# A change to a kernel

A Trainium2 kernel in Tile. Each change is traced through the code before it is run; then its result is given, and at the end why.

## The inputs

From the reference program:

~~~python
kernel_name = 'mk_seq_preln_d1_jaxref_r4_ae8c2d'
_drawn_inputs = setup_inputs
def setup_inputs(seed: int=0):
    np.random.seed(seed)
    _w = jnp.asarray
    def _L0_attn_setup():
        import jax, jax.numpy as jnp
        import numpy as np
        B, N, DIM, H = (2, 512, 256, 16)
        DH = DIM // H
        SCALE = DH ** (-0.5)
        def _rotary_emb(n, d, dtype):
            inv_freq = 1.0 / 10000.0 ** (jnp.arange(0, d, 2, dtype=jnp.float32) / d)
            freqs = jnp.outer(jnp.arange(n, dtype=jnp.float32), inv_freq)
            return jnp.concatenate([freqs, freqs], axis=-1).astype(dtype)
        def _rotate_half(x):
            x1, x2 = jnp.split(x, 2, axis=-1)
            return jnp.concatenate([-x2, x1], axis=-1)
        def _apply_rotary(freqs, t):
            return t * jnp.cos(freqs) + _rotate_half(t) * jnp.sin(freqs)
        key = jax.random.key(seed)
        ks = jax.random.split(key, 4)
        x = jax.random.normal(ks[0], (B, N, DIM), dtype=jnp.float32)
        Wq = jax.random.normal(ks[1], (DIM, DIM), dtype=jnp.float32) * DIM ** (-0.5)
        Wkv = jax.random.normal(ks[2], (DIM, DIM), dtype=jnp.float32) * DIM ** (-0.5)
        Wout = jax.random.normal(ks[3], (DIM, DIM), dtype=jnp.float32) * DIM ** (-0.5)
        bout = jnp.zeros((DIM,), dtype=jnp.float32)
        return {'x': x, 'Wq': Wq, 'Wkv': Wkv, 'Wout': Wout, 'bout': bout}
    _L0_attn_in = _L0_attn_setup()
    def _L0_ffn_setup():
        import jax, jax.numpy as jnp
        import numpy as np
        B, S, D = (4, 1024, 256)
        DD = 4 * D
        N_EXPERTS = 8
        CAPACITY = 1.0
        LN_EPS = 1e-05
        key = jax.random.key(seed)
        ks = jax.random.split(key, 8)
        s1 = 1.0 / np.sqrt(D)
        s2 = 1.0 / np.sqrt(DD)
        return {'x': jax.random.normal(ks[0], (B, S, D), jnp.float32), 'gate_w': jax.random.normal(ks[1], (N_EXPERTS, D), jnp.float32) * 0.02, 'ln_w': jnp.ones((D,), jnp.float32), 'ln_b': jnp.zeros((D,), jnp.float32), 'fc1s': jax.random.normal(ks[2], (N_EXPERTS, DD, D), jnp.float32) * s1, 'b1s': jax.random.normal(ks[3], (N_EXPERTS, DD), jnp.float32) * s1, 'fc2s': jax.random.normal(ks[4], (N_EXPERTS, D, DD), jnp.float32) * s2, 'b2s': jax.random.normal(ks[5], (N_EXPERTS, D), jnp.float32) * s2}
    _L0_ffn_in = _L0_ffn_setup()
    _d = {'L0_attn_x': _L0_attn_in['x'], 'L0_attn_Wq': _L0_attn_in['Wq'], 'L0_attn_Wkv': _L0_attn_in['Wkv'], 'L0_attn_Wout': _L0_attn_in['Wout'], 'L0_attn_bout': _L0_attn_in['bout'], 'L0_ffn_gate_w': _L0_ffn_in['gate_w'], 'L0_ffn_ln_w': _L0_ffn_in['ln_w'], 'L0_ffn_ln_b': _L0_ffn_in['ln_b'], 'L0_ffn_fc1s': _L0_ffn_in['fc1s'], 'L0_ffn_b1s': _L0_ffn_in['b1s'], 'L0_ffn_fc2s': _L0_ffn_in['fc2s'], 'L0_ffn_b2s': _L0_ffn_in['b2s']}
    _x0 = _d['L0_attn_x']
    _d['L0_attn_x'] = jax.random.normal(jax.random.fold_in(jax.random.key(seed), 1), (8, 1024, 256), dtype=_x0.dtype)
    del _x0
    return _d
def setup_inputs(seed=0):
    import zlib
    import numpy as np
    out = dict(_drawn_inputs(seed))
    spreads = {'L0_attn_bout': (0.0, 0.1), 'L0_ffn_ln_w': (1.0, 0.6), 'L0_ffn_ln_b': (0.0, 0.8)}
    factors = {'L0_ffn_b1s': 8.0, 'L0_ffn_b2s': 8.0}
    for name, (base, spread) in spreads.items():
        noise = np.random.default_rng([zlib.crc32(name.encode()), seed]).standard_normal(out[name].shape)
        drawn = base * np.exp(spread * noise) if base else spread * noise
        out[name] = jnp.asarray(drawn.astype(out[name].dtype))
    for name, factor in factors.items():
        out[name] = (out[name] * factor).astype(out[name].dtype)
    return out
~~~

## The kernel

This version passes the check below. Parts that the changes do not touch are left out, as marked.

~~~python
from contextlib import ExitStack
import concourse.bass as bass
import concourse.tile as tile
from concourse import mybir
from concourse.masks import make_identity
from concourse._compat import with_exitstack
F32 = mybir.dt.float32
F32R = mybir.dt.float32r
BF16 = mybir.dt.bfloat16
I32 = mybir.dt.int32
AF = mybir.ActivationFunctionType
ALU = mybir.AluOpType
AX = mybir.AxisListType
PSUM = bass.MemoryType.PSUM
DRAM = bass.MemoryType.DRAM
P = 128
H = 16
DH = 16
HS = 32
EPS = 1e-5
@with_exitstack
def preln_attention_moe_kernel(
# ... lines 23 to 25 left out
    wq: bass.AP,
    wkv: bass.AP,
    wout: bass.AP,
    bout: bass.AP,
    gate_t: bass.AP,
# ... lines 31 to 36 left out
    cos_t: bass.AP,
    sin_t: bass.AP,
    out: bass.AP,
):
    nc = tc.nc
    B, N, D = x.shape
    E = gate_t.shape[1]
    FF = fc1_t.shape[2]
    T = N // P
    DC = D // P
    FC = FF // P
    NT = B * T
    K = B * N // E
    KT = K // P
    ROW = D + E
    NG = H // 4
    QW = 512
    assert DC == 2 and T == 8 and N == 2 * QW and K % (4 * P) == 0 and KT <= 8
    const = ctx.enter_context(tc.tile_pool(name="const", bufs=1))
    dram = ctx.enter_context(tc.tile_pool(name="scratch", bufs=1, space=DRAM))
    rows_d = dram.tile([B * N, ROW], F32, name="rows_d")
    out_rows = out.rearrange("b n d -> (b n) d")
    ident = const.tile([P, P], F32, name="ident")
    make_identity(nc, ident)
    mhalf = const.tile([P, T], F32, name="mhalf")
    nc.gpsimd.memset(mhalf, -0.5)
    scores = const.tile([P, E, NT], F32, name="scores")
    with ExitStack() as actx:
        wts = actx.enter_context(tc.tile_pool(name="wts", bufs=1))
        side = actx.enter_context(tc.tile_pool(name="side", bufs=2))
        one = actx.enter_context(tc.tile_pool(name="one", bufs=1))
        kq = actx.enter_context(tc.tile_pool(name="kq", bufs=3))
# ... lines 69 to 164 stand in the diff
                            pp,
                            lhsT=xnT[:, c, j * P : (j + 1) * P],
                            rhs=wqkv[:, c].rearrange("p a d -> p (a d)"),
# ... lines 168 to 216 stand in the diff
            for pair in range(2):
                d0 = DH * (4 * g + 2 * pair)
                nc.sync.dma_start(
                    k.bitcast(F32)[:, pair, :],
                    halves[b][1][d0 : d0 + 2 * DH].rearrange("d j n -> (d j) n"),
                )
            grp[i] = {"k": k, "q": []}
        def load_queries(i, hf):
            b, g = divmod(i, NG)
            q = kq.tile([P, 2, QW], F32R, tag="q", name=f"q_{i}_{hf}", bufs=4)
            for pair in range(2):
                d0 = DH * (4 * g + 2 * pair)
                nc.sync.dma_start(
                    q.bitcast(F32)[:, pair, :],
                    halves[b][0][hf, d0 : d0 + 2 * DH].rearrange("d j n -> (d j) n"),
                )
            grp[i]["q"].append(q)
        def row_max(i, step, h):
            t, kh = divmod(step, 2)
            k, q = grp[i]["k"], grp[i]["q"][t // T2]
            if step % T == 0 and h == 0:
                grp[i]["nm"] = small.tile([P, 2, 4, T2], F32, tag="nm", name="nm")
            pt = ps_m.tile([P, QW], F32, tag="m", name="ps_x")
            r, j = 64 * (h % 2), t % T2
            nc.tensor.matmul(
                pt,
                lhsT=q[r : r + 64, h // 2, j * P : (j + 1) * P],
                rhs=k[r : r + 64, h // 2, kh * QW : (kh + 1) * QW],
                start=True,
                stop=True,
            )
            nc.vector.tensor_reduce(
                grp[i]["nm"][:, kh, h, j : j + 1], pt, AX.X, ALU.max, negate=True
            )
        def lay_max(i, hf):
            nm = grp[i]["nm"]
# ... lines 253 to 264 stand in the diff
                parts.bitcast(F32).rearrange("p h s t -> p (h s t)"),
                ident,
# ... lines 267 to 273 stand in the diff
                    nc.sync.dma_start(
# ... lines 275 to 296 stand in the diff
                pt.rearrange("p h q -> p (h q)"),
# ... lines 298 to 330 stand in the diff
            nc.vector.tensor_tensor(
                dst.rearrange("p t (h d) -> p t h d", h=4),
                pt[:, :, :, 0:DH],
# ... lines 334 to 354 stand in the diff
                    for c in range(DC):
                        nc.tensor.matmul(
                            po[:, j, :],
                            lhsT=aoT[:, c, t * P : (t + 1) * P],
                            rhs=wo[:, c, :],
                            start=(c == 0),
                            stop=(c == DC - 1),
# ... lines 362 to 392 stand in the diff
            nc.vector.tensor_tensor(
# ... lines 394 to 400 stand in the diff
            nc.vector.reciprocal(rs, sm)
            sc = rows[:, :, D:ROW]
            nc.vector.tensor_tensor(sc, z, rs.unsqueeze(2).to_broadcast([P, T2, E]), ALU.mult)
            t0 = b * T + hf * T2
            nc.gpsimd.tensor_copy(scores[:, :, t0 : t0 + T2].rearrange("p e t -> p t e"), sc)
# ... lines 406 to 478 stand in the diff
    act = ctx.enter_context(tc.tile_pool(name="act", bufs=2))
    hot = ctx.enter_context(tc.tile_pool(name="hot", bufs=2))
    weights = {}
    def load_weights(e):
        w1 = wpool.tile([P, DC, FF], F32, tag="w1", name=f"w1_{e}")
        nc.sync.dma_start(w1, fc1_t[e].rearrange("(c p) f -> p c f", p=P))
        w2 = wpool.tile([P, FC, D], F32, tag="w2", name=f"w2_{e}")
        nc.sync.dma_start(w2, fc2_t[e].rearrange("(c p) d -> p c d", p=P))
        weights[e] = (w1, w2)
    load_weights(0)
    lnw = sel.tile([P, DC], F32, name="lnw")
    nc.scalar.dma_start(lnw, ln_w)
    lnb = sel.tile([P, DC], F32, name="lnb")
    nc.scalar.dma_start(lnb, ln_b)
    b1 = sel.tile([P, E * FC], F32, name="b1")
    nc.scalar.dma_start(b1, b1_t)
    b2b = sel.tile([P, E, D], F32, name="b2b")
    nc.scalar.dma_start(
        b2b.rearrange("p e d -> p (e d)"),
        b2.rearrange("e d -> (e d)").unsqueeze(0).to_broadcast([P, E * D]),
    )
    ones = sel.tile([P, P], F32, name="ones")
    nc.gpsimd.memset(ones, 1.0)
    earlier = sel.tile([P, P], F32, name="earlier")
    nc.gpsimd.affine_select(
        out=earlier, in_=ones, compare_op=ALU.is_gt, fill=0.0, base=0,
        pattern=[[1, P]], channel_multiplier=-1,
    )
    carry = sel.tile([P, 2 * E, NT], F32, name="carry")
    nc.gpsimd.memset(carry, 1.0)
    nc.gpsimd.memset(carry[:, :, 0:1], 0.0)
# ... lines 510 to 515 left out
    part = sel.tile([P, 1], F32, name="part")
    nc.vector.tensor_copy(part, part_i)
    with tc.tile_pool(name="ps_sel", bufs=2, space=PSUM) as ps_sel:
        thr = sel.tile([P, E], I32, name="thr")
        nc.vector.memset(thr, 0)
        for bit in range(29, -1, -1):
            cand = it.tile([P, E], I32, tag="cand", name="cand")
            nc.vector.tensor_scalar(cand, thr, 1 << bit, None, ALU.bitwise_or)
            ge = it.tile([P, E, NT], F32, tag="ge", name="ge")
            nc.vector.tensor_tensor(
                ge, scores, cand.bitcast(F32).unsqueeze(2).to_broadcast([P, E, NT]), ALU.is_ge
            )
            cnt = it.tile([P, E], F32, tag="cnt", name="cnt")
            nc.vector.tensor_reduce(cnt, ge, AX.X, ALU.add)
            tot = ps_sel.tile([P, E], F32, tag="tot", name="tot")
            nc.tensor.matmul(tot, lhsT=ones, rhs=cnt, start=True, stop=True)
            keep = it.tile([P, E], I32, tag="keep", name="keep")
            nc.vector.tensor_scalar(
                keep, tot, float(K) - 0.5, float(1 << bit), ALU.is_ge, ALU.mult
            )
            nc.vector.tensor_tensor(thr, thr, keep, ALU.bitwise_or)
        above = sel.tile([P, 2, E, NT], F32, name="above")
        thr_b = thr.bitcast(F32).unsqueeze(2).to_broadcast([P, E, NT])
        nc.vector.tensor_tensor(above[:, 0], scores, thr_b, ALU.is_gt)
        nc.vector.tensor_tensor(above[:, 1], scores, thr_b, ALU.is_equal)
        per_tile = ps_sel.tile([P, 2, E * NT], F32, tag="cum", name="per_tile")
        in_tile = ps_sel.tile([P, 2, E * NT], F32, tag="cum", name="in_tile")
        for s in range(2):
            src = above[:, s].rearrange("p e t -> p (e t)")
            nc.tensor.matmul(per_tile[:, s, :], lhsT=ones, rhs=src, start=True, stop=True)
            nc.tensor.matmul(in_tile[:, s, :], lhsT=earlier, rhs=src, start=True, stop=True)
        pertile = sel.tile([P, 2 * E, NT], F32, name="pertile")
        nc.scalar.copy(
            pertile.rearrange("p r t -> p (r t)"), per_tile.rearrange("p s c -> p (s c)")
        )
        upto = sel.tile([P, 2 * E, NT], F32, name="upto")
        nc.vector.tensor_tensor_scan(
# ... lines 553 to 556 left out
            ALU.mult,
            ALU.add,
        )
        rank = sel.tile([P, 2 * E, NT], F32, name="rank")
        nc.vector.tensor_tensor(rank, upto, pertile, ALU.subtract)
        rank_f = rank.rearrange("p r t -> p (r t)")
        nc.vector.tensor_tensor(
            rank_f, in_tile.rearrange("p s c -> p (s c)"), rank_f, ALU.add
        )
    n_above = upto[:, 0:E, NT - 1 : NT].to_broadcast([P, E, NT])
    tie_rank = sel.tile([P, E, NT], F32, name="tie_rank")
    nc.vector.tensor_tensor(tie_rank, rank[:, E : 2 * E, :], n_above, ALU.add)
    in_k = sel.tile([P, E, NT], F32, name="in_k")
    nc.vector.tensor_scalar(in_k, tie_rank, float(K) - 0.5, None, ALU.is_lt)
    nc.vector.tensor_tensor(above[:, 1], above[:, 1], in_k, ALU.mult)
    FAR = 64.0 * P
    place = sel.tile([P, E, NT], F32, name="place")
    nc.vector.tensor_scalar(place, rank[:, 0:E, :], FAR, None, ALU.subtract)
    nc.vector.tensor_tensor(place, place, above[:, 0], ALU.mult)
    nc.vector.tensor_scalar(tie_rank, tie_rank, FAR, None, ALU.subtract)
    nc.vector.tensor_tensor(tie_rank, tie_rank, above[:, 1], ALU.mult)
    nc.vector.tensor_tensor(place, place, tie_rank, ALU.add)
    place_i = sel.tile([P, E, NT], I32, name="place_i")
    nc.vector.tensor_scalar(place_i, place, FAR, None, ALU.add)
    part_of = sel.tile([P, 2, E, NT], I32, name="part_of")
    nc.vector.tensor_scalar(part_of[:, 0], place_i, 127, None, ALU.bitwise_and)
    nc.vector.tensor_scalar(part_of[:, 1], place_i, 7, None, ALU.logical_shift_right)
    split = sel.tile([P, 2, E, NT], BF16, name="split")
    nc.vector.tensor_copy(split, part_of)
    ps_t = ctx.enter_context(tc.tile_pool(name="ps_t", bufs=1, space=PSUM))
    ps_h = ctx.enter_context(tc.tile_pool(name="ps_h", bufs=3, space=PSUM))
    ps_o = ctx.enter_context(tc.tile_pool(name="ps_o", bufs=2, space=PSUM))
    ps_i = ctx.enter_context(tc.tile_pool(name="ps_i", bufs=1, space=PSUM))
    def token_list(e):
        low = hot.tile([P, NT, P], BF16, tag="low", name=f"low_{e}")
        nc.vector.tensor_tensor(
            low,
            split[:, 0, e, :].unsqueeze(2).to_broadcast([P, NT, P]),
            lane.unsqueeze(1).to_broadcast([P, NT, P]),
# ... lines 596 to 598 left out
        nc.vector.tensor_tensor(
            high,
            split[:, 1, e, :].unsqueeze(2).to_broadcast([P, NT, KT]),
            lane[:, 0:KT].unsqueeze(1).to_broadcast([P, NT, KT]),
# ... lines 603 to 605 left out
        nc.vector.tensor_scalar(ids[:, :, 0, :], high, part, None, ALU.mult)
        nc.vector.tensor_tensor(
            ids[:, :, 1, :],
            high,
            lane[:, 0:NT].unsqueeze(2).to_broadcast([P, NT, KT]),
            ALU.mult,
# ... lines 612 to 622 left out
        nc.vector.tensor_scalar(base, pi[:, 1, :], float(P), None, ALU.mult)
        idx = it.tile([P, KT], I32, tag="idx", name=f"idx_{e}", bufs=3)
        nc.vector.tensor_tensor(idx, pi[:, 0, :], base, ALU.add)
        return idx
    def gather(e, idx, half):
        g = act.tile([P, 4, ROW], F32, tag="g", name=f"g_{e}_{half}")
        for j in range(4):
            t = 4 * half + j
# ... lines 631 to 637 left out
    def expert(e, idx, half, g):
        w1, w2 = weights[e]
        pt = ps_t.tile([P, DC, 4, P], F32, tag="pt", name="ps_y")
        for c in range(DC):
            for j in range(4):
                nc.tensor.transpose(pt[:, c, j, :], g[:, j, c * P : (c + 1) * P], ident)
        yT = act.tile([P, DC, 512], F32, tag="yT", name=f"yT_{e}_{half}")
        for c in range(DC):
            nc.vector.tensor_scalar(
                yT[:, c, :],
                pt[:, c].rearrange("p j q -> p (j q)"),
                lnw[:, c : c + 1],
                lnb[:, c : c + 1],
                ALU.mult,
                ALU.add,
            )
        hT = act.tile([P, FC, 512], F32, tag="hT", name=f"hT_{e}_{half}")
        for f in range(FC):
            ph = ps_h.tile([P, 512], F32, tag="ph", name="ps_h")
            for c in range(DC):
                nc.tensor.matmul(
# ... lines 659 to 662 left out
                    stop=(c == DC - 1),
# ... lines 664 to 667 left out
        for j in range(4):
            t = 4 * half + j
            po = ps_o.tile([P, D], F32, tag="po", name="ps_o")
# ... lines 671 to 678 left out
            o = act.tile([P, D], F32, tag="o", name="o", bufs=4)
            nc.vector.tensor_tensor(o, po, b2b[:, e, :], ALU.add)
            nc.vector.tensor_scalar(o, o, g[:, j, D + e : D + e + 1], None, ALU.mult)
            nc.gpsimd.indirect_dma_start(
# ... lines 683 to 686 left out
                compute_op=ALU.add,
            )
    n_half = KT // 4
    jobs = [(e, half) for e in range(E) for half in range(n_half)]
    lists = {0: token_list(0)}
    gathered = gather(0, lists[0], 0)
    for n, (e, half) in enumerate(jobs):
        if half == 0 and e + 1 < E:
            load_weights(e + 1)
            lists[e + 1] = token_list(e + 1)
        now = gathered
# ... lines 698 to 700 left out
        expert(e, lists[e], half, now)
def _rotary_tables(n, d):
# ... lines 703 to 706 left out
    cos, sin = np.cos(freq).astype(np.float32), np.sin(freq).astype(np.float32)
    return cos, np.concatenate([-sin, sin], axis=1)
def kernel(**inputs):
    import numpy as np
    import concourse.bacc as bacc
    from concourse.bass_utils import run_bass_kernel_spmd
# ... lines 713 to 716 left out
    cos, sin = _rotary_tables(x.shape[1], DH)
    arrays = {
        "x": x,
        "wq": a["L0_attn_Wq"],
        "wkv": a["L0_attn_Wkv"],
        "wout": a["L0_attn_Wout"],
        "bout": a["L0_attn_bout"].reshape(1, d),
        "gate_t": a["L0_ffn_gate_w"].T,
        "ln_w": a["L0_ffn_ln_w"].reshape(d // P, P).T,
# ... lines 726 to 735 left out
    args = [
        nc.dram_tensor(k, v.shape, mybir.dt.from_np(v.dtype), kind="ExternalInput").ap()
        for k, v in arrays.items()
    ]
    args.append(nc.dram_tensor("out_0", x.shape, F32, kind="ExternalOutput").ap())
# ... lines 741 to 744 left out
~~~

## The check

Each version is built for the chip and then run in the instruction-level simulator with its race detector on. The run must end, and the outputs must be finite and agree with the reference within bounds. A version can fail by a data race, a semaphore race, a deadlock, NaN or inf, wrong values, a read of memory that it has not written, or a refusal by the build. The simulator fills memory that was never written with NaN and refuses most reads of bytes that still belong to an earlier tile. Tile gives a tile its slot at its first write; tiles of one tag take their slots in the order in which the code first writes them, while other ready work may be reordered; a deadlock over slots is found when the kernel is built.

## Change 1, to the kernel above

~~~diff
--- before.py
+++ after.py
@@ -69,96 +69,157 @@
         prob = actx.enter_context(tc.tile_pool(name="prob", bufs=6))
         small = actx.enter_context(tc.tile_pool(name="small", bufs=2))
         ps_e = actx.enter_context(tc.tile_pool(name="ps_e", bufs=2, space=PSUM))
-        ps_m = actx.enter_context(tc.tile_pool(name="ps_m", bufs=3, space=PSUM))
-        ps_av = actx.enter_context(tc.tile_pool(name="ps_av", bufs=1, space=PSUM))
+        ps_m = actx.enter_context(tc.tile_pool(name="ps_m", bufs=4, space=PSUM))
         actx.enter_context(tc.manual_schedule())
         T2 = T // 2
+        LEAD = 13
+        xt_first = side.tile([P, T2, D], F32, tag="x", name="x_0_0")
+        nc.sync.dma_start(xt_first, x[0, 0:QW, :].rearrange("(t p) d -> p t d", p=P))
         wqkv = wts.tile([P, DC, 2, D], F32, name="wqkv")
-        nc.sync.dma_start(wqkv[:, :, 0, :], wq.rearrange("(c p) d -> p c d", p=P))
-        nc.sync.dma_start(wqkv[:, :, 1, :], wkv.rearrange("(c p) d -> p c d", p=P))
+        nc.scalar.dma_start(wqkv[:, :, 0, :], wq.rearrange("(c p) d -> p c d", p=P))
+        nc.scalar.dma_start(wqkv[:, :, 1, :], wkv.rearrange("(c p) d -> p c d", p=P))
         cos = wts.tile([P, T, DH // 2], F32, name="cos")
-        nc.scalar.dma_start(cos, cos_t.rearrange("(t p) d -> p t d", p=P))
+        nc.sync.dma_start(cos, cos_t.rearrange("(t p) d -> p t d", p=P))
         sin = wts.tile([P, T, 2, DH // 2], F32, name="sin")
-        nc.scalar.dma_start(
+        nc.sync.dma_start(
             sin.rearrange("p t a d -> p t (a d)"), sin_t.rearrange("(t p) d -> p t d", p=P)
         )
         wo = wts.tile([P, DC, D], F32, name="wo")
-        nc.scalar.dma_start(wo, wout.rearrange("(c p) d -> p c d", p=P))
-        gate = wts.tile([P, DC, E], F32, name="gate")
-        nc.scalar.dma_start(gate, gate_t.rearrange("(c p) e -> p c e", p=P))
+        gate = wts.tile([P, DC, HS], F32, name="gate")
         bo = wts.tile([P, D], F32, name="bo")
-        nc.scalar.dma_start(bo, bout.to_broadcast([P, D]))
         VS = DH + 1
         v_bufs = []
         for i in range(2):
             t_ = wts.tile([P, T, H * VS + HS - VS], F32, name=f"v{i}")
-            nc.gpsimd.memset(t_, 1.0)
+            (nc.vector if i == 0 else nc.gpsimd).memset(t_, 1.0)
             v_bufs.append(t_)
         blank = wts.tile([P, 2, QW], F32, name="blank")
-        nc.gpsimd.memset(blank, 0.0)
+        nc.vector.memset(blank, 0.0)
         top_bufs = []
         for i in range(2):
             t_ = wts.tile([P, 2, QW], F32R, name=f"top{i}")
-            nc.gpsimd.tensor_copy(t_, blank)
+            nc.vector.tensor_copy(t_, blank)
             top_bufs.append(t_)
         ones_f = wts.tile([P, P], F32, name="ones_f")
-        nc.gpsimd.memset(ones_f, 1.0)
+        nc.vector.memset(ones_f, 1.0)
         ones_r = wts.tile([P, P], F32R, name="ones_r")
-        nc.gpsimd.tensor_copy(ones_r, ones_f)
+        nc.vector.tensor_copy(ones_r, ones_f)
+        def load_late_weights():
+            nc.sync.dma_start(wo, wout.rearrange("(c p) d -> p c d", p=P))
+            nc.gpsimd.memset(gate, 0.0)
+            nc.sync.dma_start(gate[:, :, 0:E], gate_t.rearrange("(c p) e -> p c e", p=P))
+            nc.sync.dma_start(bo, bout.to_broadcast([P, D]))
         halves, outs, grp = {}, {}, {}
+        class Task:
+            def __init__(self, gen, after=None):
+                self.gen, self.after, self.ready, self.kind = gen, after, -(10**6), "s"
+            def advance(self, now):
+                got = next(self.gen, None)
+                if got is None:
+                    self.kind = None
+                    if self.after is not None:
+                        self.after()
+                elif isinstance(got, int):
+                    self.ready, self.kind = now + got, "s"
+                else:
+                    self.kind = got
         def row_stats(src, tag):
             mv = small.tile([P, T2, 2], F32, tag=f"mv_{tag}", name=f"mv_{tag}")
             for t in range(T2):
+                if t % 2 == 0:
+                    yield "s"
                 st = small.tile([P, nc.vector.BN_STATS_DIM], F32, tag="bnst", name="bnst", bufs=4)
                 nc.vector.bn_stats(st, src[:, t, :])
                 nc.vector.bn_aggr(mv[:, t, :], st)
-                if t % 2 == 1:
-                    yield
             ve = small.tile([P, T2], F32, tag=f"ve_{tag}", name=f"ve_{tag}")
             nc.gpsimd.tensor_scalar(ve, mv[:, :, 1], EPS, None, ALU.add)
             rstd = small.tile([P, T2], F32, tag=f"rs_{tag}", name=f"rs_{tag}")
             nc.gpsimd.tensor_tensor(rstd, ve, mhalf[:, 0:T2], ALU.pow)
             return mv, rstd
-        def scaled(dst, src, stats):
+        def scaled(eng, dst, src, stats):
             mv, rstd = stats
             for t in range(T2):
-                nc.gpsimd.tensor_scalar(
+                eng.tensor_scalar(
                     dst[:, t, :], src[:, t, :], mv[:, t, 0:1], rstd[:, t : t + 1],
                     ALU.subtract, ALU.mult,
                 )
-        def transposed(dst, src):
+        def transposed(src):
             pt = ps_m.tile([P, QW], F32, tag="m", name="ps_t")
             for t in range(T2):
                 nc.tensor.transpose(pt[:, t * P : (t + 1) * P], src(t), ident)
-            nc.scalar.copy(dst, pt)
+            return pt
+        def rotate(b, t, pp, qk):
+            hd = DH // 2
+            first = b == 0
+            eng = nc.vector if first else nc.gpsimd
+            if first:
+                pe = side.tile([P, 2 * D], F32, tag="pe", name="pe")
+                raw = pp
+            else:
+                pe = side.tile([P, 2 * D], F32, tag="pe", name="pe")
+                nc.scalar.copy(pe, pp)
+                raw = pe
+            v4 = raw.rearrange("p (h a d) -> p h a d", a=2, d=hd)
+            u = side.tile([P, 2 * H, DH], F32, tag="u", name="u")
+            for a in range(2):
+                s3 = sin[:, t, a, :].unsqueeze(1).to_broadcast([P, 2 * H, hd])
+                eng.tensor_tensor(u[:, :, a * hd : (a + 1) * hd], v4[:, :, 1 - a, :], s3, ALU.mult)
+            c4 = cos[:, t, :].unsqueeze(1).unsqueeze(1).to_broadcast([P, 2 * H, 2, hd])
+            eng.tensor_tensor(pe.rearrange("p (h a d) -> p h a d", a=2, d=hd), v4, c4, ALU.mult)
+            nc.gpsimd.tensor_tensor(
+                qk.rearrange("p a d -> p (a d)"), pe, u.rearrange("p h d -> p (h d)"), ALU.add
+            )
+            kd = v_bufs[b % 2][:, t, 0 : H * VS].rearrange("p (h d) -> p h d", d=VS)[:, :, 0:DH]
+            nc.gpsimd.tensor_copy(kd, qk[:, 1, :].rearrange("p (h d) -> p h d", d=DH))
+        def split_halves(b, hf, c, s, pt):
+            q_d, k_d = halves[b]
+            hi = side.tile([P, QW], F32R, tag="hi", name="hi")
+            lo = side.tile([P, QW], F32R, tag="lo", name="lo")
+            if b == 0:
+                nc.scalar.copy(hi, pt)
+                nc.vector.tensor_tensor(lo, pt, hi.bitcast(F32), ALU.subtract)
+            else:
+                full = side.tile([P, QW], F32, tag="full", name="full")
+                nc.scalar.copy(full, pt)
+                nc.gpsimd.tensor_copy(hi, full)
+                nc.gpsimd.tensor_tensor(lo, full, hi.bitcast(F32), ALU.subtract)
+            rows = slice(c * P, (c + 1) * P)
+            for part, src_t in enumerate((hi, lo)):
+                if s == 0:
+                    dst = q_d[hf, rows, 2 * part : 2 * part + 2, :]
+                else:
+                    dst = k_d[rows, part::2, hf * QW : (hf + 1) * QW]
+                nc.sync.dma_start(dst, src_t.bitcast(F32).unsqueeze(1).to_broadcast([P, 2, QW]))
+        def load_x(b, hf):
+            xt = side.tile([P, T2, D], F32, tag="x", name=f"x_{b}_{hf}")
+            nc.sync.dma_start(
+                xt, x[b, hf * QW : (hf + 1) * QW, :].rearrange("(t p) d -> p t d", p=P)
+            )
+            return xt
         def prologue(b):
-            vt = v_bufs[b % 2]
             q_d = dram.tile([2, D, 4, QW], F32, tag="q_d", name=f"q_d{b}", bufs=2)
             k_d = dram.tile([D, 4, N], F32, tag="k_d", name=f"k_d{b}", bufs=2)
             halves[b] = (q_d, k_d)
-            xts = []
+            if b == 0:
+                xts = [xt_first, load_x(b, 1)]
+            else:
+                xts = [load_x(b, hf) for hf in range(2)]
+                yield 2
+            qks = []
             for hf in range(2):
-                xt = side.tile([P, T2, D], F32, tag="x", name=f"x_{b}_{hf}")
-                nc.sync.dma_start(
-                    xt, x[b, hf * QW : (hf + 1) * QW, :].rearrange("(t p) d -> p t d", p=P)
-                )
-                xts.append(xt)
-                if hf == 0:
-                    yield
-                    yield
-                xt = xts[hf]
-                stats = yield from row_stats(xt, "a")
-                xn = side.tile([P, T2, D], F32, tag="n", name=f"xn_{b}_{hf}")
-                scaled(xn, xt, stats)
-                yield
-                yield
-                xnT = side.tile([P, DC, QW], F32, tag="T", name=f"xnT_{b}_{hf}")
+                stats = yield from row_stats(xts[hf], "a")
+                xn = one.tile([P, T2, D], F32, tag="n", name=f"xn_{b}_{hf}")
+                scaled(nc.vector if b == 0 else nc.gpsimd, xn, xts[hf], stats)
+                yield 3
+                yield "x"
+                xnT = one.tile([P, DC, QW], F32, tag="T", name=f"xnT_{b}_{hf}")
                 for c in range(DC):
-                    transposed(xnT[:, c, :], lambda t: xn[:, t, c * P : (c + 1) * P])
-                    yield
-                qk = one.tile([P, T2, 2, D], F32, tag="qk", name=f"qk_{b}_{hf}")
+                    pt = transposed(lambda t: xn[:, t, c * P : (c + 1) * P])
+                    nc.scalar.copy(xnT[:, c, :], pt)
+                qk = side.tile([P, T2, 2, D], F32, tag="qk", name=f"qk_{b}_{hf}")
+                qks.append(qk)
                 for j in range(T2):
-                    t = T2 * hf + j
+                    yield "x"
                     pp = ps_m.tile([P, QW], F32, tag="m", name="ps_p")
                     for c in range(DC):
                         nc.tensor.matmul(
@@ -168,49 +229,15 @@
                             start=(c == 0),
                             stop=(c == DC - 1),
                         )
-                    pe = side.tile([P, 2 * D], F32, tag="pe", name="pe")
-                    nc.scalar.copy(pe, pp)
-                    hd = DH // 2
-                    v4 = pe.rearrange("p (h a d) -> p h a d", a=2, d=hd)
-                    u = side.tile([P, 2 * H, DH], F32, tag="u", name="u")
-                    for a in range(2):
-                        s3 = sin[:, t, a, :].unsqueeze(1).to_broadcast([P, 2 * H, hd])
-                        nc.gpsimd.tensor_tensor(
-                            u[:, :, a * hd : (a + 1) * hd], v4[:, :, 1 - a, :], s3, ALU.mult
-                        )
-                    c4 = cos[:, t, :].unsqueeze(1).unsqueeze(1).to_broadcast([P, 2 * H, 2, hd])
-                    nc.gpsimd.tensor_tensor(v4, v4, c4, ALU.mult)
-                    nc.gpsimd.tensor_tensor(
-                        qk[:, j].rearrange("p a d -> p (a d)"),
-                        pe,
-                        u.rearrange("p h d -> p (h d)"),
-                        ALU.add,
-                    )
-                    kd = vt[:, t, 0 : H * VS].rearrange("p (h d) -> p h d", d=VS)[:, :, 0:DH]
-                    nc.gpsimd.tensor_copy(kd, qk[:, j, 1, :].rearrange("p (h d) -> p h d", d=DH))
-                    yield
-                yield
-                yield
+                    rotate(b, T2 * hf + j, pp, qk[:, j])
+            for hf in range(2):
+                if hf == 1:
+                    yield 2
                 for c in range(DC):
+                    yield "x"
                     for s in range(2):
-                        full = side.tile([P, QW], F32, tag="full", name="full")
-                        transposed(full, lambda j: qk[:, j, s, c * P : (c + 1) * P])
-                        hi = side.tile([P, QW], F32R, tag="hi", name="hi")
-                        nc.gpsimd.tensor_copy(hi, full)
-                        lo = side.tile([P, QW], F32R, tag="lo", name="lo")
-                        nc.gpsimd.tensor_tensor(lo, full, hi.bitcast(F32), ALU.subtract)
-                        rows = slice(c * P, (c + 1) * P)
-                        for part, src_t in enumerate((hi, lo)):
-                            if s == 0:
-                                dst = q_d[hf, rows, 2 * part : 2 * part + 2, :]
-                            else:
-                                dst = k_d[rows, part::2, hf * QW : (hf + 1) * QW]
-                            nc.sync.dma_start(
-                                dst,
-                                src_t.bitcast(F32).unsqueeze(1).to_broadcast([P, 2, QW]),
-                            )
-                        yield
-            outs[b] = side.tile([P, T, D], F32, tag="ao", name=f"ao_{b}")
+                        pt = transposed(lambda j: qks[hf][:, j, s, c * P : (c + 1) * P])
+                        split_halves(b, hf, c, s, pt)
         def load_keys(i):
             b, g = divmod(i, NG)
             k = kq.tile([P, 2, N], F32R, tag="k", name=f"k_{i}")
@@ -253,12 +280,11 @@
             both = small.tile([P, 4, T2], F32, tag="both", name="both")
             nc.vector.tensor_tensor(both, nm[:, 0], nm[:, 1], ALU.min)
             parts = small.tile([P, 4, 2, T2], F32R, tag="parts", name="parts")
-            nc.gpsimd.tensor_copy(parts[:, :, 0, :], both)
-            nc.gpsimd.tensor_tensor(
+            nc.vector.tensor_copy(parts[:, :, 0, :], both)
+            nc.vector.tensor_tensor(
                 parts[:, :, 1, :], both, parts[:, :, 0, :].bitcast(F32), ALU.subtract
             )
-            yield
-            yield
+            yield "y"
             pt = ps_m.tile([P, QW], F32, tag="m", name="ps_l")
             nc.tensor.transpose(
                 pt[0 : 8 * T2, 0:P],
@@ -267,7 +293,7 @@
             )
             rows = small.tile([8 * T2, P], F32, tag="mrows", name="mrows")
             nc.scalar.copy(rows, pt[0 : 8 * T2, 0:P])
-            top = top_bufs[(2 * i + hf) % 2]
+            top = top_bufs[hf]
             for h in range(4):
                 for part in range(2):
                     r = 64 * (h % 2) + part
@@ -275,22 +301,31 @@
                         top.bitcast(F32)[r : r + 1, h // 2, :],
                         rows[T2 * (2 * h + part) : T2 * (2 * h + part + 1), :],
                     )
-        def score_exp(i, half, kt, pair):
+        def score_pass(i, half, kt, h, last, pt):
             k, q = grp[i]["k"], grp[i]["q"][half]
-            top = top_bufs[half]
+            r, pair = 64 * (h % 2), h // 2
+            nc.tensor.matmul(
+                pt[:, h % 2, :],
+                lhsT=ones_r[r : r + 64, :]
+                if last
+                else k[r : r + 64, pair, kt * P : (kt + 1) * P],
+                rhs=(top_bufs[half] if last else q)[r : r + 64, pair, :],
+                start=not last,
+                stop=last,
+            )
+        def step_pair(pair, max_job, exp_job):
+            e0, e1 = 2 * pair, 2 * pair + 1
+            if exp_job is None:
+                for h in (e0, e1):
+                    row_max(*max_job, h)
+                return None
             pt = ps_e.tile([P, 2, QW], F32, tag="e", name="ps_s")
-            for first in (True, False):
-                for a in range(2):
-                    r = 64 * a
-                    nc.tensor.matmul(
-                        pt[:, a, :],
-                        lhsT=k[r : r + 64, pair, kt * P : (kt + 1) * P]
-                        if first
-                        else ones_r[r : r + 64, :],
-                        rhs=q[r : r + 64, pair, :] if first else top[r : r + 64, pair, :],
-                        start=first,
-                        stop=not first,
-                    )
+            if max_job is not None:
+                row_max(*max_job, e0)
+            score_pass(*exp_job, e1, False, pt)
+            score_pass(*exp_job, e0, False, pt)
+            score_pass(*exp_job, e1, True, pt)
+            score_pass(*exp_job, e0, True, pt)
             e = prob.tile([P, 2, QW], F32, tag="e", name="e")
             nc.scalar.activation(
                 e.rearrange("p h q -> p (h q)"),
@@ -298,33 +333,43 @@
                 AF.Exp,
                 scale=DH**-0.5,
             )
+            if max_job is not None:
+                row_max(*max_job, e1)
             return e
-        def weigh_values(i, half, kt, es):
+        def weigh_values(i, half, chunk):
             b, g = divmod(i, NG)
-            if kt == 0:
-                grp[i]["av"] = ps_av.tile([P, QW], F32, tag="av", name="ps_av")
-            pa = grp[i]["av"]
-            for h in range(4):
-                c = VS * (4 * g + h)
-                nc.tensor.matmul(
-                    pa[HS * h : HS * (h + 1), :],
-                    lhsT=v_bufs[b % 2][:, kt, c : c + HS],
-                    rhs=es[h // 2][:, h % 2, :],
-                    start=(kt == 0),
-                    stop=(kt == T - 1),
-                )
-            if kt == T - 1:
-                urgent.append(divide(i, half, pa))
-        def divide(i, half, pa):
+            pa = ps_m.tile([P, QW], F32, tag="m", name="ps_av")
+            for n, (kt, es) in enumerate(chunk):
+                for h in range(4):
+                    c = VS * (4 * g + h)
+                    nc.tensor.matmul(
+                        pa[HS * h : HS * (h + 1), :],
+                        lhsT=v_bufs[b % 2][:, kt, c : c + HS],
+                        rhs=es[h // 2][:, h % 2, :],
+                        start=(n == 0),
+                        stop=(n == len(chunk) - 1),
+                    )
+            if chunk[0][0] == 0:
+                grp[i]["av"] = small.tile([P, QW], F32, tag="av", name="av")
+                nc.scalar.copy(grp[i]["av"], pa)
+            else:
+                av = grp[i]["av"]
+                part = small.tile([P, QW], F32, tag="avp", name="avp", bufs=3)
+                nc.scalar.copy(part, pa)
+                nc.gpsimd.tensor_tensor(av, av, part, ALU.add)
+                if chunk[-1][0] == T - 1:
+                    urgent.append(Task(divide(i, half, av)))
+        def divide(i, half, av):
             b, g = divmod(i, NG)
-            av = small.tile([P, QW], F32, tag="av_sb", name="av_sb")
-            nc.scalar.copy(av, pa)
-            yield
+            yield 2
+            yield "x"
             pt = ps_m.tile([P, T2, 4, HS], F32, tag="m", name="ps_d")
             for t in range(T2):
                 nc.tensor.transpose(
                     pt[:, t].rearrange("p h d -> p (h d)"), av[:, t * P : (t + 1) * P], ident
                 )
+            if b not in outs:
+                outs[b] = side.tile([P, T, D], F32, tag="ao", name=f"ao_{b}")
             rden = small.tile([P, T2, 4, 1], F32, tag="rden", name="rden")
             nc.vector.reciprocal(rden, pt[:, :, :, DH : DH + 1])
             dst = outs[b][:, T2 * half : T2 * (half + 1), 4 * g * DH : 4 * (g + 1) * DH]
@@ -334,21 +379,23 @@
                 rden.to_broadcast([P, T2, 4, DH]),
                 ALU.mult,
             )
+            finished[(i, half)] = True
+        finished = {}
         def epilogue(b, hf):
             ao = outs[b]
             tok = slice(hf * QW, (hf + 1) * QW)
-            xt = side.tile([P, T2, D], F32, tag="x", name=f"xr_{b}_{hf}")
+            xt = one.tile([P, T2, D], F32, tag="xr", name=f"xr_{b}_{hf}")
             nc.sync.dma_start(xt, x[b, tok, :].rearrange("(t p) d -> p t d", p=P))
             nc.gpsimd.tensor_tensor(
                 xt, xt, bo.unsqueeze(1).to_broadcast([P, T2, D]), ALU.add
             )
-            aoT = side.tile([P, DC, QW], F32, tag="T", name=f"aoT_{b}_{hf}")
+            yield "x"
+            aoT = one.tile([P, DC, QW], F32, tag="aoT", name=f"aoT_{b}_{hf}")
             for c in range(DC):
-                transposed(
-                    aoT[:, c, :], lambda t: ao[:, T2 * hf + t, c * P : (c + 1) * P]
-                )
-                yield
+                pt = transposed(lambda t: ao[:, T2 * hf + t, c * P : (c + 1) * P])
+                nc.scalar.copy(aoT[:, c, :], pt)
             for t2 in range(T2 // 2):
+                yield "x"
                 po = ps_m.tile([P, 2, D], F32, tag="m", name="ps_o")
                 for j in range(2):
                     t = 2 * t2 + j
@@ -362,31 +409,37 @@
                         )
                 sl = xt[:, 2 * t2 : 2 * t2 + 2, :]
                 nc.vector.tensor_tensor(sl, po, sl, ALU.add)
-                yield
             stats = yield from row_stats(xt, "b")
-            xf = side.tile([P, T2, D], F32, tag="n", name=f"xf_{b}_{hf}")
-            scaled(xf, xt, stats)
+            xf = one.tile([P, T2, D], F32, tag="xf", name=f"xf_{b}_{hf}")
+            scaled(nc.gpsimd, xf, xt, stats)
             nc.gpsimd.tensor_tensor(xt, xt, xf, ALU.add)
             nc.sync.dma_start(out[b, tok, :].rearrange("(t p) d -> p t d", p=P), xt)
-            yield
-            yield
+            yield 2
             stats = yield from row_stats(xf, "c")
             rows = side.tile([P, T2, ROW], F32, tag="rows", name=f"rows_{b}_{hf}")
-            scaled(rows[:, :, 0:D], xf, stats)
-            xfT = side.tile([P, DC, QW], F32, tag="T", name=f"xfT_{b}_{hf}")
+            scaled(nc.gpsimd, rows[:, :, 0:D], xf, stats)
+            yield "x"
+            xfT = one.tile([P, DC, QW], F32, tag="aoT", name=f"xfT_{b}_{hf}")
             for c in range(DC):
-                transposed(xfT[:, c, :], lambda t: xf[:, t, c * P : (c + 1) * P])
-                yield
-            pl = ps_m.tile([P, T2, E], F32, tag="m", name="ps_g")
-            for t in range(T2):
-                for c in range(DC):
+                pt = transposed(lambda t: xf[:, t, c * P : (c + 1) * P])
+                nc.scalar.copy(xfT[:, c, :], pt)
+            yield "y"
+            pg = ps_m.tile([P, QW], F32, tag="m", name="ps_g")
+            for c in range(DC):
+                for t in range(T2):
                     nc.tensor.matmul(
-                        pl[:, t, :],
-                        lhsT=xfT[:, c, t * P : (t + 1) * P],
-                        rhs=gate[:, c, :],
+                        pg[HS * t : HS * (t + 1), 0:P],
+                        lhsT=gate[:, c, :],
+                        rhs=xfT[:, c, t * P : (t + 1) * P],
                         start=(c == 0),
                         stop=(c == DC - 1),
                     )
+            lg = small.tile([P, P], F32, tag="lg", name="lg")
+            nc.scalar.copy(lg, pg[:, 0:P])
+            yield "y"
+            pl = ps_m.tile([P, QW], F32, tag="m", name="ps_gt")
+            nc.tensor.transpose(pl[:, 0:P], lg, ident)
+            pl = pl[:, 0:P].rearrange("p (t e) -> p t e", t=T2)[:, :, 0:E]
             lm = small.tile([P, T2], F32, tag="lm", name="lm")
             nc.vector.tensor_reduce(lm, pl, AX.X, ALU.max)
             z = small.tile([P, T2, E], F32, tag="z", name="z")
@@ -394,7 +447,7 @@
                 z, pl, lm.unsqueeze(2).to_broadcast([P, T2, E]), ALU.subtract
             )
             nc.scalar.activation(z, z, AF.Exp)
-            yield
+            yield "s"
             sm = small.tile([P, T2], F32, tag="sm", name="sm")
             nc.vector.tensor_reduce(sm, z, AX.X, ALU.add)
             rs = small.tile([P, T2], F32, tag="rsm", name="rsm")
@@ -406,73 +459,95 @@
             nc.sync.dma_start(
                 rows_d[t0 * P : (t0 + T2) * P, :].rearrange("(t p) d -> p t d", p=P), rows
             )
-        urgent, queue = [], []
-        def piece():
-            for gen in list(urgent):
-                if next(gen, urgent) is urgent:
-                    urgent.remove(gen)
-            while queue:
-                if next(queue[0], queue) is queue:
-                    queue.pop(0)
-                else:
-                    break
-        def drain():
-            while urgent or queue:
-                piece()
-        queue.append(prologue(0))
-        drain()
-        load_keys(0)
-        load_queries(0, 0)
-        load_queries(0, 1)
-        load_keys(1)
-        load_queries(1, 0)
-        n_groups = B * NG
-        before = None
-        starting = None
-        for i in range(-1, n_groups):
+        urgent, starts, ends = [], [], []
+        n_steps = B * NG * 2 * T
+        ready = {}
+        def run_pieces(s, heavy, light=True):
+            for tasks in (urgent, starts, ends):
+                first = tasks is not urgent
+                for task in list(tasks)[: 1 if first else None]:
+                    if task.ready > s or task.kind == "x" and heavy < 1:
+                        continue
+                    if task.kind == "y" and not light:
+                        continue
+                    if task.kind == "x":
+                        heavy -= 1
+                    task.advance(s)
+                    if task.kind is None:
+                        tasks.remove(task)
+        def finish(tasks):
+            while tasks:
+                task = tasks[0]
+                task.advance(0)
+                if task.kind is None:
+                    tasks.remove(task)
+        def mark_ready(b):
+            def mark():
+                ready[b] = True
+            return mark
+        loads = []
+        for i in range(B * NG):
+            loads.append((16 * (i - 2) if i > 2 else -(10**6), i // NG, load_keys, (i,)))
+            for hf in range(2):
+                n = 2 * i + hf
+                loads.append((8 * (n - 3) if n > 3 else -(10**6), i // NG, load_queries, (i, hf)))
+        def run_loads(s):
+            while loads and loads[0][0] <= s and ready.get(loads[0][1]):
+                _, _, fn, args = loads.pop(0)
+                fn(*args)
+        starts.append(Task(prologue(0), mark_ready(0)))
+        finish(starts)
+        run_loads(-(10**6))
+        load_late_weights()
+        before = []
+        for s in range(-LEAD, n_steps + 1):
+            i, step = divmod(s, 2 * T)
             b, g = divmod(i, NG)
-            if i >= 0:
-                if g == 0 and b + 1 < B:
-                    starting = prologue(b + 1)
-                    queue.append(starting)
-                if g == 1 and b > 0:
-                    queue.append(epilogue(b - 1, 1))
-                if i + 1 < n_groups:
-                    load_queries(i + 1, 1)
-                if i + 2 < n_groups:
-                    while g == NG - 2 and starting in queue:
-                        piece()
-                    load_keys(i + 2)
-            for step in range(2 * T):
-                half, kt = divmod(step, T)
-                if i == n_groups - 1 and step == T + 2:
-                    queue.append(epilogue(b, 0))
-                if i >= 0 and step == T and i + 2 < n_groups:
-                    load_queries(i + 2, 0)
+            half, kt = divmod(step, T)
+            m = s + LEAD
+            mi, mstep = divmod(m, 2 * T)
+            with_max, with_exp = m < n_steps, 0 <= s < n_steps
+            if with_max and mstep == 0 and mi % NG == 0 and not ready.get(mi // NG):
+                finish(starts)
+            if s >= 0 and g == 0 and step == 0 and b + 1 < B:
+                starts.append(Task(prologue(b + 1), mark_ready(b + 1)))
+                while len(ends) > 2:
+                    finish(ends[:1])
+                    ends.pop(0)
+            run_loads(s)
+            if with_exp or with_max:
                 es = []
-                if i >= 0:
-                    es.append(score_exp(i, half, kt, 0))
-                if i + 1 < n_groups:
-                    row_max(i + 1, step, 0)
-                if i >= 0:
-                    es.append(score_exp(i, half, kt, 1))
-                if i + 1 < n_groups:
-                    row_max(i + 1, step, 1)
-                if before is not None:
-                    weigh_values(*before)
-                before = (i, half, kt, es) if i >= 0 else None
-                if i + 1 < n_groups:
-                    row_max(i + 1, step, 2)
-                    row_max(i + 1, step, 3)
-                    if kt == T - 1:
-                        urgent.append(lay_max(i + 1, half))
-                piece()
-                if i >= 0 and g == NG - 1 and step == T + 2 and b + 1 < B:
-                    queue.append(epilogue(b, 0))
-        weigh_values(*before)
-        drain()
-        queue.append(epilogue(B - 1, 1))
-        drain()
+                for pair in range(2):
+                    es.append(
+                        step_pair(
+                            pair,
+                            (mi, mstep) if with_max else None,
+                            (i, half, kt) if with_exp else None,
+                        )
+                    )
+                if with_exp:
+                    if s % 2 == 0 and before:
+                        weigh_values(*before[0][:2], [c[2] for c in before])
+                        before = []
+                    before.append((i, half, (kt, es)))
+            elif before:
+                weigh_values(*before[0][:2], [c[2] for c in before])
+            if with_max and mstep % T == T - 1:
+                task = Task(lay_max(mi, mstep // T))
+                urgent.append(task)
+                task.advance(s)
+            odd = s % 2 == 1 or not with_max or not with_exp
+            run_pieces(s, 1 if odd else 0, odd)
+            for hf in range(2):
+                if s >= 0 and b < B and finished.pop((NG * b + NG - 1, hf), None):
+                    ends.append(Task(epilogue(b, hf)))
+                if b > 0 and finished.pop((NG * b - 1, hf), None):
+                    ends.append(Task(epilogue(b - 1, hf)))
+        finish(urgent)
+        for hf in range(2):
+            if finished.pop((NG * B - 1, hf), None):
+                ends.append(Task(epilogue(B - 1, hf)))
+        finish(ends)
     wpool = ctx.enter_context(tc.tile_pool(name="wpool", bufs=2))
     sel = ctx.enter_context(tc.tile_pool(name="sel", bufs=1))
     it = ctx.enter_context(tc.tile_pool(name="it", bufs=2))
~~~

### Trace

1. Hunks in order.
- Hunk 1: `ps_m` goes from 3 to 4 bufs and `ps_av` is removed. `gate` is padded to 32 columns and `wo`, `gate`, `bo` load late. It adds `Task`, `rotate`, `split_halves`; tags `n`, `T` move to `one`, `qk` to `side`.
- Hunk 2: both halves are projected before the splits; `outs[b]` leaves `prologue`.
- Hunks 3 and 4: `parts` is written on VectorE; `top_bufs[hf]`.
- Hunk 5: `score_pass` and `step_pair` interleave `row_max` with the score matmuls.
- Hunk 6: values are weighed two `kt` at a time in `ps_m`; SBUF tags `av`, `avp`; `ao` is made in `divide`.
- Hunks 7 to 9: epilogue tags `xr`, `aoT`, `xf` in `one`; gate logits go through `pg`, `lg` and a transpose.
- Hunk 10: new driver, `LEAD = 13`, s from -13 to 512.

2. Does PSUM fit? `ps_e` holds 2 × 2 banks and `ps_m` 4 × 1, which makes 8 of 8. Every `m` tile gets its last reader before the next `yield`: `pl` is last read into `z`, ahead of `yield "s"`. No `m` slot is held across a yield.

3. Does SBUF fit? Bytes per partition, small tiles rounded up to 32:
- `const`: 512+32+2048 = 2592.
- `wts`: 4096+256+512+2048+256+1024+2×9184+4096+8192+1024 = 39872.
- `side`: 2×(x 4096, pe 2048, u 2048, hi/lo/full 6144, qk 8192, ao 8192, rows 4224) = 69888.
- `one`: 5×4096 = 20480.
- `kq`: 3×8192+4×4096 = 40960.
- `prob`: 6×4096 = 24576.
- `small`: av 4096, avp 6144, mrows 1024, lg 1024, remaining tags 1920 = 14208.

The total is 212576. The Trainium skill, "SBUF — State Buffer", gives about 208 KiB usable after the descriptor scratch, which is 212992. It fits with 416 bytes to spare, and the figure is approximate.

4. Is `top_bufs[hf]` overwritten while in use? Take n = 2i+hf. `lay_max` starts at m = 8n+7, so s = 8n-6, which is even. Its `"y"` part runs at 8n-5. The previous readers (n-2) ran at 8n-16 to 8n-9, and the new readers start at 8n. For n=0, `with_exp` is false, so the `"y"` part runs at s=-6. `nm` is fetched in the immediate `task.advance(s)`, before the next step replaces it. The write sits between the two groups of readers.

5. Slots of `k`, `q` and `e`. `k_i` loads at 16(i-2), and `k_{i-3}` is last read at 16(i-2)-1. `q` number n loads at 8(n-3), and n-4 is last read at 8(n-3)-1; its first use is at 8n-13. For batch 1, `finish(starts)` at s=51 precedes `run_loads(51)`, so `k_4` exists for `row_max(4, 0, 0)`. Steps 0 and 1 hold four `e` tiles, step 2 adds two, and `weigh_values` then reads the first four: six live against `bufs=6`.

6. Accumulation groups. `pa` and `pg` each carry four groups in one bank, at partitions 0, 32, 64 and 96, each with `start` on its first matmul. The Trainium skill, "PSUM — Partial Sum Buffer", states that groups in different quadrants of one bank are independent. In `step_pair`, `pt[:, 0]` (rows 0-63) and `pt[:, 1]` (rows 64-127) are separate banks, each with start before stop. Chunks are (0,1), (2,3), (4,5), (6,7) and never straddle a half. The last chunk is caught by `elif before` at s=512. `av` is copied at kt 0 and added to three times, giving the full sum.

7. Gate layout. `pg[32t+e, token]` is written on all 128 partitions, with rows e ≥ 8 zero from `memset(gate, 0.0)`. The transpose gives `[token, 32t+e]`, and `[:, :, 0:E]` picks the logits. `load_late_weights()` is issued before any epilogue, so `wo`, `gate` and `bo` are written first.

8. Operand legality. For b=0, `rotate` and `split_halves` give VectorE one PSUM input each, and GpSimd sees only `pe`, `u`, `qk`. In `rotate`, `u` is formed from `v4` before `pe` is multiplied in place. The VectorE read of `pt` depends on `hi`, so it follows the ScalarE read. On ScalarE or VectorE writing float32r the Trainium skill does not say; the elements are 4 bytes in SBUF.

9. `av` and `v_bufs`. `divide` for n is queued at 8n+8, reaches `"x"` at 8n+10 and runs at 8n+11; its slot is needed again at 8n+18. The last weighing of batch b-1 is issued at s=64b, and the first `rotate` of `prologue(b+1)` comes about 13 steps later. Both reads precede the reuse.

10. Can `ao` (2 slots) deadlock? `ao_b` is first written at 64b+11 and needs the `aoT` transposes of `epilogue(b-2, 1)` issued earlier. `divide` takes the heavy slot at s ≡ 3 mod 8. Relative to 64b, the prologue takes 9, 13, 15, 17, 21, 29, 31, 33, 37, 39, 41, 45 and 49, and is finished by force at 51.
- `epilogue(0,1)` reads `ao` at 111, against 139.
- `epilogue(1,1)` reads at 183, against 203.
- `epilogue(2,1)` reads at 255, against 267.
- At 320 `len(ends)` is 3, so `epilogue(3,0)` is forced out; `epilogue(3,1)` reads at 321, against 331. Batch 4 repeats this at 385, against 395.
- At 448 nothing is forced, since b+1 = B. `epilogue(5,0)` runs its `xfT` transposes at 447 and ends at 452. `epilogue(5,1)` starts at 453 and reads at 455, against 459.

Every release comes before the write that needs it.

11. Single-slot tags. Only the head of `ends` advances, so epilogues do not overlap. `xfT` reuses `aoT` after the `po` matmuls. `xn` and `xnT` of the second half follow all readers of the first. After the loop, `finish(urgent)` completes `divide(31,1)` and the last epilogue is appended. Every yield now gives a string or an integer, so `None` marks only the end of a task.

12. Weighing. No fault follows from the printed lines. The riskiest point is SBUF: 212576 bytes against about 212992, so a small further reservation would end in a refusal by the build. Next come the float32r writes from ScalarE and VectorE. The tightest ordering on tag `ao` is the first write of `ao_7` at 459, closed by the `aoT` transposes of `epilogue(5,1)` at 455. The forecast is a pass, with a build refusal as the main alternative.

Verdict before the run: it passes the check (chance of passing: 62 in 100).

### Result

The version passed the check.

## Why change 1 passed

A near version deadlocked:

~~~text
DeadlockException: Deadlock detected!
Tile ao_6_16280 (needed by I-17350, InstTensorTensor from kernel.py::375) is waiting for a slot of tag 'ao' of pool 'side' (bufs=2); all of that tag's slots are held by ao_4_10788, ao_5_13531.
Tile ps_x_17389 (needed by I-17390, InstMatmult from kernel.py::269) is waiting for a slot of tag 'm' of pool 'ps_m' (bufs=4); all of that tag's slots are held by ps_d_17343, ps_x_17367, ps_x_17376, ps_x_17380.
Tile q_26_1_17516 (needed by I-17517, InstDMACopy from kernel.py::257) is waiting for a slot of tag 'q' of pool 'kq' (bufs=4); all of that tag's slots are held by q_24_1_16287, q_25_0_16498, q_25_1_16818, q_26_0_17179.
[cut]
~~~

From that version to this one:

~~~diff
--- before.py
+++ after.py
@@ -239,5 +239,4 @@
                         pt = transposed(lambda j: qks[hf][:, j, s, c * P : (c + 1) * P])
                         split_halves(b, hf, c, s, pt)
-            outs[b] = side.tile([P, T, D], F32, tag="ao", name=f"ao_{b}")
         def load_keys(i):
             b, g = divmod(i, NG)
@@ -370,4 +369,6 @@
                     pt[:, t].rearrange("p h d -> p (h d)"), av[:, t * P : (t + 1) * P], ident
                 )
+            if b not in outs:
+                outs[b] = side.tile([P, T, D], F32, tag="ao", name=f"ao_{b}")
             rden = small.tile([P, T2, 4, 1], F32, tag="rden", name="rden")
             nc.vector.reciprocal(rden, pt[:, :, :, DH : DH + 1])
@@ -511,4 +512,7 @@
             if s >= 0 and g == 0 and step == 0 and b + 1 < B:
                 starts.append(Task(prologue(b + 1), mark_ready(b + 1)))
+                while len(ends) > 2:
+                    finish(ends[:1])
+                    ends.pop(0)
             run_loads(s)
             if with_exp or with_max:
~~~

The weak place is tag `ao` of `side`, which has two slots. The rule comes from the code and the message: Tile gives a slot at the first write and `tc.manual_schedule()` keeps each engine in the written order, so `ao_b`, first written in `divide` at s = 64b+11, needs the `aoT` transposes of `epilogue(b-2, 1)` issued earlier. Only the head of `ends` advances, and `divide` and the prologue take most `"x"` steps, so the epilogues fall behind.

The line that keeps it right is `while len(ends) > 2: finish(ends[:1]); ends.pop(0)`. By hand count (not run) it fires at s = 320 and 384, and `epilogue(4, 1)` then reads `ao_4` at 385, before 395.

The near version lacks that loop. Its other difference, the `tile()` call for `ao` standing in `prologue`, does not move the slot, which is still given at the first write in `divide`. By the same count `epilogue(3, 1)` still reads at 327, before 331, but `epilogue(4, 0)` ends only at 394 and `epilogue(4, 1)` would read at 407. This matches the message: `ao_6_16280` waits while `ao_4_10788` and `ao_5_13531` hold both slots. The waits on tags `m` and `q` likely follow: `ps_d_17343` is held until that stalled write reads it. Such a deadlock is found while building and gives no program.

The loop stands under `b + 1 < B`, so it does not fire at 448; `ao_7` has four steps of margin, 455 against 459.

The trace in hindsight. Step 10 decided it; its step numbers and the sum of 212576 bytes in step 3 recount correctly. It ran the forcing loop but did not count the schedule without it, and step 12 ranked SBUF space above it.

One slip, in step 8: "GpSimd sees only `pe`, `u`, `qk`"; it also writes `kd`, a view of `v_bufs` in SBUF, which is legal.

Step 3 assumed the unprinted `BN_STATS_DIM` fits in 32 bytes. The result settles that the build accepts the SBUF total and the float32r writes from ScalarE and VectorE; the chip is not run.

To carry over. Under `tc.manual_schedule()`, when a change reschedules queued tasks around a two-slot tag, count the step of each tile's first write against the step of the last read of the tile two back, for every batch, since the lag grows from batch to batch. Check on which trips a forced drain fires and on which its condition skips it.
